# A change to a kernel

A Trainium2 kernel in raw Bass. Each change is traced through the code before it is run; then its result is given, and at the end why.

## The inputs

From the reference program:

~~~python
kernel_name = 'mk_adaln_d2_jaxref_r8_7bc368'
~~~

The reference program's inputs, by name, type and shape:

~~~text
L0_attn_hidden_states: float32 [1, 2048, 128]
L0_attn_q_w: float32 [1024, 128]
L0_attn_k_w: float32 [256, 128]
L0_attn_v_w: float32 [256, 128]
L0_attn_o_w: float32 [128, 1024]
L0_attn_dw_r: float32 [128, 1, 7]
L0_attn_pw_r: float32 [128, 128]
L0_attn_dw_i: float32 [128, 1, 7]
L0_attn_pw_i: float32 [128, 128]
L0_attn_gate_w: float32 [128, 128]
L0_attn_alpha_raw: float32 [1]
L0_ffn_w1_w: float32 [512, 128]
L0_ffn_w1_s: float32 [512]
L0_ffn_w2_w: float32 [512, 128]
L0_ffn_w2_s: float32 [512]
L0_ffn_h1_w: float32 [512, 512]
L0_ffn_h1_s: float32 [512]
L0_ffn_h2_w: float32 [512, 512]
L0_ffn_h2_s: float32 [512]
L0_ffn_w3_w: float32 [128, 512]
L0_ffn_w3_s: float32 [128]
L0_c: float32 [1, 128]
L0_wmod: float32 [128, 768]
L1_attn_qkv_w: float32 [384, 128]
L1_attn_qkv_b: float32 [384]
L1_attn_fc_w: float32 [128, 128]
L1_attn_fc_b: float32 [128]
L1_ffn_rw1: float32 [128, 512]
L1_ffn_rb1: float32 [512]
L1_ffn_rw2: float32 [512, 8]
L1_ffn_rb2: float32 [8]
L1_ffn_W1: float32 [8, 128, 512]
L1_ffn_b1: float32 [8, 512]
L1_ffn_W2: float32 [8, 512, 128]
L1_ffn_b2: float32 [8, 128]
L1_c: float32 [1, 128]
L1_wmod: float32 [128, 768]
~~~

## The kernel

This version passes the check below. Parts that the changes do not touch are left out, as marked.

~~~python
from collections import namedtuple
from contextlib import ExitStack
import numpy as np
import concourse.bass as bass
from concourse import mybir
F32 = mybir.dt.float32
F32R = mybir.dt.float32r
BF16 = mybir.dt.bfloat16
I32 = mybir.dt.int32
ALU = mybir.AluOpType
ACT = mybir.ActivationFunctionType
AX = mybir.AxisListType.X
P = 128
TOK = 2048
NT = TOK // P
TB = TOK // 512
C = 64
NCH = TOK // C
M = C // 2 + 1
KL = 4
NH_ = M - KL
KS = 7
HEADS, KV, HD = 16, 4, 64
FF = 512
FB = FF // P
# ... lines 26 to 29 left out
EXP = 8
SCALE1 = float(D1) ** -0.5
LEAD = 21
CONSTS = [("ident", 128), ("before", 64), ("ones", 128), ("lo_q", 1), ("lo_k", 1), ("one_rows", 1)]
MODS = [("c", 2), ("wmod0", 768), ("wmod1", 768), ("dft", 4 * M), ("idft", 128), ("mask_row", 128),
        ("mask_col", 512)]
SPECTRAL = [("qw", 1024), ("kw", 256), ("vw", 256), ("ow", 1024), ("dw_r", KS), ("dw_i", KS), ("pw_r", 128),
            ("pw_i", 128), ("gate_w", 128), ("alpha", 1)]
FFN = [("w1", 512), ("w2", 512), ("h1", 2048), ("h2", 2048), ("w3", 512), ("s1", 4), ("s2", 4), ("hs1", 4),
# ... lines 39 to 44 left out
SLOTS = 256
# ... lines 46 to 50 left out
ln_z zT_ready hT_ready hT_first hT_second w_first w_second weight_split af_ready ah_ready bh_ready hb_free diag_ready tables bcast_ready bcast_copied dft_ready spec_copied dc_ready qkv_ready q_copied
# ... lines 52 to 56 left out
gains_made x_biased aux_ready zero_set buf_zero index_made index_real moe_consts row_made row_twin rh_ready rh_copied
sc_ready sc_part rw2_ready sc_read pick_step picked gate_exp gate_step prod_made place_ready placed slot_ready sent count_ready tab_step b1_step y_scaled
gtT_ready gtT_copied b2_ready base_ready w_in0 w_in1 w_in2 w_in3 w_in4 read_in0 read_in1
read_in2 read_in3 read_in4 w1_hi w1_lo gT_ready gh_ready hh_ready gl_ready eh_ready eh_copied ey_ready target_ready scaled added0 added1
first_added out_ready out_done""".split()
def adaln_pair(nc, x_in, consts_in, mods_in, spectral_in, ffn_in, attn_in, moe_in, out):
    with ExitStack() as ctx:
        def sb(name, shape, dt=F32, where=ctx, side=None):
            return where.enter_context(nc.sbuf_tensor(name, shape, dt, side=side))
        sem = namedtuple("Semaphores", SEMS)(*[ctx.enter_context(nc.semaphore(n)) for n in SEMS])
        ps = ctx.enter_context(nc.psum_tensor("ps", [P, 8, 512], F32))
        x = sb("x", [P, NT, P])
        idle_s = sb("idle_s", [P, 4])
        z = sb("z", [P, NT, P])
        hT = sb("hT", [P, TOK])
        CW = sb("CW", [P, width(CONSTS)])
        AW = sb("AW", [P, width(ATTN)])
        MW = sb("MW", [P, width(ROUTER)])
        st = sb("st", [P, NT, 6])
        mv = sb("mv", [P, NT, 2])
        ve = sb("ve", [P, NT])
        sd = sb("sd", [P, NT])
        rstd = sb("rstd", [P, NT])
# ... lines 80 to 98 left out
        qb_lo = sb("qb_lo", [P, HG])
        kb_one = sb("kb_one", [P, HG])
        fcbg = sb("fcbg", [P, 1])
        fcb_all = sb("fcb_all", [P, 1])
# ... lines 103 to 110 stand in the diff
        l0 = ExitStack()
        with l0:
            FW = sb("FW", [P, width(FFN)], where=l0)
            spectral = ExitStack()
            with spectral:
                DW = sb("DW", [P, width(MODS)], where=spectral)
                SW = sb("SW", [P, width(SPECTRAL)], where=spectral)
# ... lines 118 to 122 left out
                YT = sb("YT", [P, NT, P], where=spectral)
# ... lines 124 to 136 left out
            hT0 = [sb(f"hT0_{i}", [P, TOK], F32R, where=l0) for i in range(2)]
            w1_ = [sb(f"w1_{i}", [P, 2, FF], F32R, where=l0, side="right") for i in range(2)]
            h1_ = [sb(f"h1_{i}", [P, FB * FF], F32R, where=l0, side="right") for i in range(2)]
# ... lines 140 to 148 left out
        with ExitStack() as queries:
            Qs = sb("Qs", [P, HG, TOK], F32R, where=queries, side="right")
        hT1 = [sb(f"hT1_{i}", [P, TOK], F32R, side="right") for i in range(2)]
        rw1_ = [sb(f"rw1_{i}", [P, FF], F32R, side="right") for i in range(2)]
        OnT = sb("OnT", [P, 2, 512], side="right")
        zx = sb("zx", [P, NT, 2, ROW], side="right")
        rh = sb("rh", [P, 2, FB, 512], side="right")
        sc = sb("sc", [P, NT, EXP], side="right")
        cmp = sb("cmp", [P, 4, EXP, EXP], side="right")
        tie = sb("tie", [P, 4, EXP, EXP], side="right")
        rank = sb("rank", [P, 4, EXP], side="right")
        root = sb("root", [P, 3, 8], side="right")
        rw2p = sb("rw2p", [P, FB, 32], side="right")
        sel = sb("sel", [P, EXP], side="right")
# ... lines 163 to 169 stand in the diff
        l1 = ExitStack()
        with l1:
            Ks = sb("Ks", [P, HG, TOK], F32R, where=l1)
            Qb = sb("Qb", [P, HG, 512], F32R, where=l1)
            V = sb("V", [P, NT, H1 * VW], where=l1)
# ... lines 175 to 183 left out
        with l2:
            top = sb("top", [P, NT], where=l2)
            gs = sb("gs", [P, NT], where=l2)
            gate = sb("gate", [P, NT, EXP], where=l2)
            both_gates = sb("both_gates", [P, NT, 2, EXP], where=l2)
            gate2 = sb("gate2", [P, NT, 2], where=l2)
# ... lines 190 to 199 left out
            expert = sb("expert", [P, TILES], I32, where=l2)
            place = sb("place", [P, TILES], I32, where=l2)
# ... lines 202 to 210 left out
            target = sb("target", [P, 2, 2], I32, where=l2)
            gh = sb("gh", [P, 2, SLOTS], where=l2)
            ghh = sb("ghh", [P, 2, SLOTS], F32R, where=l2)
            ghl = sb("ghl", [P, 2, SLOTS], F32R, where=l2)
            eh = sb("eh", [P, 2, FB, SLOTS], where=l2)
            ye = sb("ye", [P, 2, 2, P], where=l2)
            yin = sb("yin", [P, 2, NT, P], where=l2)
        full, hi = probs[:, 0:4, :], probs[:, 4:8, :].bitcast(F32R)
        def columns(tensor, pack):
            at, views = 0, {}
            for name, n in pack:
                views[name] = tensor[:, at:at + n]
                at += n
            return views
        cw, dw_, sw, fw, aw, mw = (columns(t, p) for t, p in ((CW, CONSTS), (DW, MODS), (SW, SPECTRAL), (FW, FFN),
                                                              (AW, ATTN), (MW, ROUTER)))
        ident = cw["ident"]
        def wide(ap, shape, axis):
            return ap.unsqueeze(axis).broadcast_to(shape)
        def bank(n):
            return ps[:, n, :]
# ... lines 232 to 255 left out
        last_k = 4 * (256 - LEAD + 1)
        def score(n):
            return bank((4, 5, 7)[n % 3] if n < last_k else (3, 4, 5, 7)[n % 4])
        w_in = (sem.w_in0, sem.w_in1, sem.w_in2, sem.w_in3, sem.w_in4)
# ... lines 260 to 266 stand in the diff
        def turned_bank(k, b):
            return ((1, 2, 6, 7), (1, 2, 3, 0))[k - 1][b]
        def up_bank(fb):
            return bank((0, 1, 4, 5)[fb])
        def turn_bank(*what):
            if what == ("turn", 16):
                return 4
            at = turn_at[what]
            return 2 * (at % 2) if at <= last_nat else at % 2
        first_turn = turn_bank("turn", 15)
        last_turn = 1 - first_turn
        def rh_bank(tb, fb):
            return (6, 4, 5, 7)[fb] if tb == 3 else (2, first_turn)[fb % 2]
        def part_bank(tb):
            return 6 if tb == 3 else 2
        def head_bank(b):
            return 5 if b == 3 else first_turn
        def fc_bank(b):
            return (2, last_turn, last_turn, 7)[b]
        tail = (("heads", 0), None, ("fc", 0), ("heads", 1), None, ("fc", 1), ("heads", 2), None, ("fc", 2), None,
# ... lines 287 to 293 stand in the diff
        def wait_turn(engine, *what):
            at = turn_at[what]
            behind = at - 2 if at <= last_nat else at - 1
            if behind >= 0:
# ... lines 298 to 304 left out
        items = [("stack", n) for n in range(20)] + [("value", u) for u in range(NT // 2)] \
# ... lines 306 to 323 left out
        def norm_no(k, t):
            return 1 + [m == k and a <= t < b for m, a, b in norms].index(True)
        def table_no(k, t):
            return 1 + [m == k and a <= t < b for m, a, b in by_table].index(True)
        def rows_made(k, t):
            at = norm_no(k, t) - 1
            return sum(b - a + 1 for _, a, b in norms[:at]) + 2 + t - norms[at][1]
# ... lines 331 to 336 left out
        def _(sp):
# ... lines 338 to 348 left out
            for grp in range(16):
                sp.wait_ge(sem.rows_read, grp + 1)
                for part in range(2):
                    sp.dma_start(Qb[24 + part:P:32, grp % 4, :].bitcast(F32), mT[4 * part:4 * part + 4, :].bitcast(F32)) \
                      .then_inc(sem.mrow_in, 16)
                if 2 <= grp < 13:
                    sp.dma_start(buf_rows[:, 12 * (grp - 2):12 * (grp - 1), :], wide(zeros[:, :], [P, 12, ROW], 1)).then_inc(sem.buf_zero, 16)
            out_tiles = out.rearrange("(t p) d -> p t d", p=P)
            pairs = buf.rearrange("(p q) d -> p q d", q=2)
            sp.wait_ge(sem.tab_step, 13)
# ... lines 359 to 372 left out
            sp.wait_ge(sem.sent, 16 * 2 * NT)
# ... lines 374 to 379 left out
            outputs = yk.rearrange("(c p t) d -> p c t d", c=2, t=NT)
# ... lines 381 to 390 left out
        def _(pool):
            pool.memset(xhi[:, :, :, 0:KS - 1], 0.0).then_inc(sem.zero_set, 1)
            pool.memset(Kp[:, :, :, :], 0.0).then_inc(sem.zero_set, 1)
            pool.memset(zeros[:, :], 0.0).then_inc(sem.zero_set, 1)
            pool.iota(index[:, row_at:row_at + 2 * NT], [[TOK, 2], [1, NT]], base=-2 * TOK, channel_multiplier=NT) \
# ... lines 396 to 402 stand in the diff
            pool.tensor_copy(index_f[:, :], index[:, :]).then_inc(sem.index_real, 1)
            pool.wait_ge(sem.mods_in, 16)
            pool.tensor_copy(mrow[:, :], dw_["mask_row"][0:32, :]).then_inc(sem.mask_ready, 1)
# ... lines 406 to 433 left out
            def split_max(grp):
                at = 3 * grp
# ... lines 436 to 441 left out
                pool.wait_ge(sem.m_step, at + 2)
# ... lines 443 to 466 left out
            pool.tensor_tensor(fcg[:, :], aw["fc"], gb[:, 2, :], ALU.mult).then_inc(sem.gains_made, 1)
            pool.wait_ge(sem.ln_z, rows_made(2, 15))
            pool.wait_ge(sem.zT_ready, TB * 2)
            for b in range(TB):
                part_z, xt = z[:, 4 * b:4 * b + 4, :], x[:, 4 * b:4 * b + 4, :]
                pool.tensor_tensor(part_z, part_z, wide(gb[:, 3, :], [P, 4, P], 1), ALU.mult).then_inc(sem.z_scaled, 1)
                pool.tensor_tensor(xt, xt, wide(gb[:, 4, :], [P, 4, P], 1), ALU.add).then_inc(sem.z_scaled, 1)
                pool.wait_ge(sem.z_scaled, 2 * b + 2)
                pool.tensor_tensor(xt, xt, part_z, ALU.add).then_inc(sem.x_biased, 1)
            for grp in range(1, 16):
# ... lines 477 to 479 left out
                if grp == 13:
                    pool.wait_ge(sem.moe_in, 48)
                    pool.tensor_copy(rw1_[0][:, :], mw["rw1"]).then_inc(sem.weight_split, 1)
                    pool.memset(rw2p[:, :, :], 0.0).then_inc(sem.rw2_ready, 1)
                    pool.wait_ge(sem.weight_split, 6)
                    pool.tensor_tensor(rw1_[1][:, :], mw["rw1"], rw1_[0][:, :].bitcast(F32), ALU.subtract).then_inc(sem.weight_split, 1)
                    pool.wait_ge(sem.rw2_ready, 1)
                    pool.tensor_copy(rw2p[:, :, 0:EXP], mw["rw2"].rearrange("p (f e) -> p f e", e=EXP)).then_inc(sem.rw2_ready, 1)
            pool.wait_ge(sem.index_real, 1)
            for c in range(2):
                pool.tensor_copy(zx[:, :, c, P], index_f[:, row_at + NT * c:row_at + NT * c + NT]).then_inc(sem.row_made, 1)
# ... lines 491 to 493 left out
            for b in range(TB):
                pool.wait_ge(sem.row_twin, b + 1)
                pool.wait_ge(sem.slot_ready, b + 1)
                for t in range(4 * b, 4 * b + 4):
                    for c in range(2):
                        pool.indirect_dma_start(buf[:, :], bass.IndirectOffsetOnAxis(slot[:, t, c:c + 1], 0), zx[:, t, c, :], None,
                                                bounds_check=EXP * TOK - 1, oob_is_err=False).then_inc(sem.sent, 16)
            for i in range(TILES):
                pool.wait_ge(sem.target_ready, i + 1)
                pool.wait_ge(sem.scaled, i + 1)
                for q in range(2):
                    pool.indirect_dma_start(yk[:, :], bass.IndirectOffsetOnAxis(target[:, i % 2, q:q + 1], 0), ye[:, i % 2, q, :], None,
                                            bounds_check=2 * TOK - 1, oob_is_err=False).then_inc(added[i % 2], 16)
        @block_.scalar
        def _(act):
# ... lines 509 to 514 left out
            def ln_std(k, t=0):
                no = norm_no(k, t)
                mine = slice(*norms[no - 1][1:])
                act.wait_ge(sem.ln_var, table_no(k, t))
                act.activation(sd[:, mine], ve[:, mine], ACT.Sqrt).then_inc(sem.ln_std, 1)
            def ln_out(k, b):
                act.wait_ge(sem.zT_ready, TB * (k - 1) + b + 1)
                at = turned_bank(k, b)
                act.activation(hT[:, 512 * b:512 * b + 512], bank(at), ACT.Identity,
                               bias=modv[:, 3 * k:3 * k + 1], scale=cv[:, k:k + 1]).then_inc(sem.hT_ready, 1)
                if k != 2:
                    first = (hT0 if k == 1 else hT1)[0]
                    act.activation(first[:, 512 * b:512 * b + 512], bank(at), ACT.Identity,
                                   bias=modv[:, 3 * k:3 * k + 1], scale=cv[:, k:k + 1]) \
# ... lines 529 to 539 left out
            for n in range(4):
                act.wait_ge(sem.qkv_ready, n + 1)
                act.activation(QT[:, 2 * n:2 * n + 2, :], bank(4 + n).rearrange("p (b n) -> p b n", b=2),
                               ACT.Copy).then_inc(sem.q_copied, 1)
# ... lines 544 to 555 left out
            def low_exp(i):
# ... lines 557 to 559 left out
                for b in range(G4):
                    act.activation(Pn[:, i % 4, b, :], ps[:, low_bank[i % 4], b * P:b * P + P], ACT.Exp,
                                   bias=sneg[:, i % 4, b:b + 1], scale=float(HD) ** -0.5,
# ... lines 563 to 565 left out
            for i, (ri, j) in enumerate(groups):
                act.wait_ge(sem.pT_ready, i + 1)
                act.activation(PT[:, i % 2, :], bank(2 + i % 2), ACT.Copy).then_inc(sem.pT_copied, 1)
# ... lines 569 to 578 left out
            for b in range(4):
                act.wait_ge(sem.yT_ready, b + 1)
                act.activation(YT[:, 4 * b:4 * b + 4, :], tiles4(bank(1 + b)), ACT.Copy).then_inc(sem.yT_copied, 1)
            act.activation(idle_s[:, 0:1], cw["ones"][:, 0:1], ACT.Sqrt).then_inc(sem.tables, 1)
            ln_std(1)
            ln_out(1, 0)
            act.activation(idle_s[:, 1:2], cw["ones"][:, 0:1], ACT.Tanh).then_inc(sem.tables, 1)
            act.wait_ge(sem.vec, 19)
            def ffn_gates(tb, then=None):
                def first_part(fb):
                    act.wait_ge(sem.af_ready, 4 * tb + fb + 1)
                    act.activation(act_a[0][:, fb, :], af[:, fb % 2, :], ACT.Copy).then_inc(sem.ah_ready, 1)
# ... lines 591 to 599 left out
            def gains():
                act.wait_ge(sem.bcast_ready, 5)
                act.activation(gb[:, 0:4, :], ps[:, 7, :].rearrange("p (n d) -> p n d", n=4), ACT.Copy).then_inc(sem.bcast_copied, 1)
                act.activation(gb[:, 4, :], ps[:, 6, 0:P], ACT.Copy).then_inc(sem.bcast_copied, 1)
            def split_h2():
                act.activation(h2_[0][:, :], fw["h2"], ACT.Copy).then_inc(sem.weight_split, 1)
# ... lines 606 to 634 left out
            act.activation(idle_s[:, 2:3], cw["ones"][:, 0:1], ACT.Sqrt).then_inc(sem.tables, 1)
# ... lines 636 to 639 left out
            def stack(n):
# ... lines 641 to 644 left out
                act.activation(hi[:, n % 4, :], bank(item_bank("stack", n)), ACT.Identity, bias=(kb_lo, qb_lo)[kq][:, hg:hg + 1],
                               scale=cw[("lo_k", "lo_q")[kq]]).then_inc(sem.kq_hi, 1)
                if n >= early:
                    act.activation(full[:, n % 4, :], bank(item_bank("stack", n)), ACT.Identity,
                                   bias=(kb_one, aw["qb1"])[kq][:, hg:hg + 1]).then_inc(sem.kq_full, 1)
            def value_tiles(u):
# ... lines 651 to 653 left out
                act.activation(V[:, 2 * u:2 * u + 2, :].rearrange("p t (h w) -> p t h w", w=VW)[:, :, :, 0:D1],
                               bank(item_bank("value", u)).rearrange("p (t h w) -> p t h w", t=2, w=VW)[:, :, :, 0:D1],
                               ACT.Copy).then_inc(sem.v_copied, 1)
            def copy_max_rows(grp):
# ... lines 658 to 660 left out
                act.activation(mT[:, :], ps[0:8, turn_bank("rows", grp), :], ACT.Copy).then_inc(sem.rows_read, 1)
            def exps(s):
                if s % 16 == (rows_kt + 1) % 16 and 0 < s < 240:
                    copy_max_rows(s // 16 + 1)
                for g in range(G4):
                    if s % 16 == 2 and g == 0 and s > 16:
                        act.wait_ge(sem.pv_ready, 16 * (s // 16))
                        act.activation(U[:, :], bank(6), ACT.Copy).then_inc(sem.u_copied, 1)
# ... lines 669 to 680 left out
            act.activation(idle_s[:, 3:4], cw["ones"][:, 0:1], ACT.Exp).then_inc(sem.tables, 1)
            for part_ in range(2 * LEAD):
                for kind, n in between(part_):
                    (stack if kind == "stack" else value_tiles)(n)
                if part_ == 37:
                    copy_max_rows(0)
            for s in range(256):
# ... lines 688 to 707 stand in the diff
                    act.wait_ge(sem.gl_ready, i - 1)
                act.activation(gh[:, i % 2, :], ps[:, 6 + i % 2, 0:SLOTS], ACT.Identity, bias=modv[:, 9:10], scale=cv[:, 3:4]) \
                   .then_inc(sem.gh_ready, 1)
                if i > 1:
                    act.wait_ge(sem.eh_ready, 4 * (i - 1))
                act.activation(ghh[:, i % 2, :], ps[:, 6 + i % 2, 0:SLOTS], ACT.Identity, bias=modv[:, 9:10], scale=cv[:, 3:4]) \
                   .then_inc(sem.hh_ready, 1)
            def hidden(i):
# ... lines 716 to 719 left out
                for fb in range(FB):
                    act.wait_ge(sem.eh_ready, 4 * i + fb + 1)
                    act.activation(eh[:, i % 2, fb, :], up_bank(fb)[:, 0:SLOTS], ACT.Relu, bias=b1[:, i, fb:fb + 1]) \
# ... lines 723 to 734 left out
            for tb in range(TB):
# ... lines 736 to 738 left out
                act.activation(gtT[:, tb % 2, :], ps[0:8, 6 + tb % 2, :], ACT.Copy).then_inc(sem.gtT_copied, 1)
# ... lines 740 to 745 left out
        def _(pe):
# ... lines 747 to 819 left out
            pe.matmul(ps[:, 3, 0:1], aw["fc"], vcol[:, :], start=True, stop=True).then_inc(sem.vbias_ready, 1)
# ... lines 821 to 839 left out
            def unread(to, count):
                for _ in range(count):
                    pe.matmul(bank(to), ident, aw["kw1"], start=True, stop=True)
# ... lines 843 to 948 left out
            def turn_outputs(grp):
                pe.wait_ge(sem.u_copied, grp)
                wait_turn(pe, "turn", grp)
                for qt in range(4):
                    last = pe.transpose(ps[:, turn_bank("turn", grp), qt * P:qt * P + P], U[:, qt * P:qt * P + P], ident)
                last.then_inc(sem.bank_ready, 1)
# ... lines 955 to 979 left out
            def heads(b):
                if 0 < b < 3:
                    pe.wait_ge(sem.oT_copied, b)
                elif b == 3:
                    pe.wait_ge(sem.bank_read, reads[-1])
                for i in range(4):
                    last = pe.transpose(ps[:, head_bank(b), i * P:i * P + P], z[:, 4 * b + i, :], ident)
                last.then_inc(sem.oT_ready, 1)
            def fc(b):
                pe.wait_ge(sem.oT_copied, b + 1)
                pe.wait_ge(sem.gains_made, 1)
                if b == 1:
                    pe.wait_ge(sem.rows_read, 16)
                if 0 < b < 3:
                    pe.wait_ge(sem.aux_ready, b)
                for i in range(4):
                    last = pe.matmul(ps[:, fc_bank(b), i * P:i * P + P], OnT[:, b % 2, i * P:i * P + P], fcg[:, :],
                                     start=True, stop=True)
                last.then_inc(sem.fc_ready, 1)
            def turn_z(b):
# ... lines 1000 to 1004 left out
                if 0 < b:
                    pe.wait_ge(sem.rh_copied, 5 * b - 1)
# ... lines 1007 to 1009 left out
            def router(tb, fb):
                pe.wait_ge(sem.weight_split, 7)
                pe.wait_ge(sem.hT_second, TB + tb + 1)
                if tb < 3 and fb > 1:
                    pe.wait_ge(sem.rh_copied, 5 * tb + fb - 1)
                elif tb and fb == 0:
                    pe.wait_ge(sem.rh_copied, 5 * tb)
                elif tb == 0 and fb == 1:
                    pe.wait_ge(sem.bank_read, turn_read("turn", 15))
                three(bank(rh_bank(tb, fb)), both(rw1_, every, slice(fb * P, fb * P + P)), both(hT1, every, cols(tb, 512)),
                      True, True).then_inc(sem.rh_ready, 1)
            def scores_turned(tb):
                pe.wait_ge(sem.rh_copied, 5 * tb + 4)
                pe.wait_ge(sem.rw2_ready, 2)
                for fb in range(FB):
                    last = pe.matmul(ps[32 * fb:32 * fb + 32, part_bank(tb), :], rw2p[:, fb, :], rh[:, tb % 2, fb, :],
                                     start=True, stop=True, skip_group_check=True)
                last.then_inc(sem.sc_part, 1)
            def router_scores(tb):
                pe.wait_ge(sem.rh_copied, 5 * tb + 5)
                pe.wait_ge(sem.moe_consts, 3)
                if tb:
                    pe.wait_ge(sem.prod_made, tb)
                else:
                    pe.wait_ge(sem.aux_ready, 3)
                for qt in range(4):
                    last = pe.matmul(ps[:, last_turn, qt * EXP:qt * EXP + EXP], partT[:, qt * P:qt * P + P], sel[:, :],
# ... lines 1037 to 1054 stand in the diff
                    if n == 1 or 5 < n < 14:
                        keep_warm()
                    return
                stage, b = tail[n][0:2]
                if stage == "heads":
                    heads(b)
                elif stage == "fc":
                    fc(b)
                elif stage == "turn_z":
                    turn_z(b)
                elif stage == "router":
                    router(b, tail[n][2])
                elif stage == "scores_turned":
                    scores_turned(b)
                elif stage == "scores":
                    router_scores(b)
                else:
                    places(b)
            def step(s):
# ... lines 1074 to 1076 left out
                def scores(g):
# ... lines 1078 to 1087 left out
                scores(0)
                if 0 < s <= 256 - LEAD:
                    nat(s - 1 + LEAD, 1)
                scores(1)
# ... lines 1092 to 1099 left out
                scores(2)
                if s < 256 - LEAD:
                    nat(s + LEAD, 0)
                scores(3)
# ... lines 1104 to 1111 left out
                if kt == turn_kt and s > 16:
                    if s // 16 == 15:
                        pe.wait_ge(sem.hT_ready, TB * 2 + 1)
                    turn_outputs(s // 16)
                if kt == rows_kt and s < 240:
                    max_rows(s // 16 + 1)
            for n in range(early):
                if n == 2:
                    pe.wait_ge(sem.w3_scaled, TB)
                if n == 4:
                    unread(0, 1)
# ... lines 1123 to 1126 left out
            unread(0, 3)
# ... lines 1128 to 1136 left out
            unread(item_bank("stack", len(stacks) - 4), 3)
            pe.wait_ge(sem.kq_full, len(stacks) - early)
            pe.wait_ge(sem.v_copied, NT // 2)
            keep_busy(2)
            for s in range(256):
                step(s)
            for s in (254, 255):
# ... lines 1144 to 1169 stand in the diff
                    pe.wait_ge(sem.gtT_copied, tb - 1)
                else:
                    pe.wait_ge(sem.hh_ready, TILES)
                    pe.wait_ge(sem.gh_ready, TILES)
# ... lines 1174 to 1176 left out
            def bias_sums(tb):
                pe.wait_ge(sem.gtT_copied, tb + 1)
                pe.wait_ge(sem.moe_consts, 2)
                pe.wait_ge(sem.eh_copied, 4 * TILES)
                if tb > 1:
                    pe.wait_ge(sem.base_ready, tb - 1)
                for qt in range(4):
                    last = pe.matmul(ps[:, 4 + tb % 2, qt * P:qt * P + P], gtT[:, tb % 2, qt * P:qt * P + P], eb2g[:, :],
# ... lines 1185 to 1191 stand in the diff
                pe.wait_ge(read_in[i % 5], 16 * (i // 5 + 1))
                if i > 1:
                    pe.wait_ge(sem.hh_ready, i - 1)
                for q in range(2):
                    last = pe.transpose(ps[:, 6 + i % 2, q * P:q * P + P], gz[:, i % 5, q, 0:P], ident)
                last.then_inc(sem.gT_ready, 1)
            def up(i):
                pe.wait_ge(sem.w1_lo, i + 1)
                pe.wait_ge(sem.gl_ready, i + 1)
                for fb in range(FB):
                    if i:
                        pe.wait_ge(sem.eh_copied, 4 * (i - 1) + fb + 1)
                    at = slice(fb * P, fb * P + P)
                    three(up_bank(fb)[:, 0:SLOTS], (w1h[:, i % 2, at], w1l[:, i % 2, at]), (ghh[:, i % 2, :], ghl[:, i % 2, :]), True, True) \
# ... lines 1206 to 1216 left out
            pe.wait_ge(sem.rh_copied, 5 * TB)
# ... lines 1218 to 1220 left out
            pe.wait_ge(sem.tab_step, 1)
# ... lines 1222 to 1235 left out
        def _(dve):
# ... lines 1237 to 1247 left out
            def inverse(k, t=0):
                no = norm_no(k, t)
                mine = slice(*norms[no - 1][1:])
                dve.wait_ge(sem.ln_std, table_no(k, t))
                dve.reciprocal(rstd[:, mine], sd[:, mine]).then_inc(sem.ln_z, 1)
                dve.wait_ge(sem.ln_z, rows_made(k, norms[no - 1][1]) - 1)
            def normal(k, first, last):
                for t in range(first, last):
                    to = z[:, t, :] if k < 3 else zx[:, t, 0, 0:P]
# ... lines 1257 to 1311 left out
            def low_top(i):
# ... lines 1313 to 1315 left out
                dve.tensor_reduce(smax[:, p, :], s4, AX, ALU.max).then_inc(sem.s_max, 1)
# ... lines 1317 to 1338 left out
            dve.tensor_reduce(vcol[:, :], vdiag[:, :], AX, ALU.add).then_inc(sem.vbias_step, 1)
# ... lines 1340 to 1361 left out
            for n in range(4):
# ... lines 1363 to 1365 left out
                dve.scalar_tensor_tensor(
                    out=tmp, in0=ps[:, 4 + n, 0:16 * NH_].rearrange("p (c f) -> p c f", f=NH_), scalar=gv[:, 0:1],
                    in1=wide(g_sb[:, c], [P, 16, NH_], 2), op0=ALU.mult, op1=ALU.mult).then_inc(sem.pw_step, 1)
                dve.wait_ge(sem.pw_step, n + 1)
                keep = NH_ - ri
                to = M + KL - 1 if ri else KL
# ... lines 1372 to 1387 left out
            dve.tensor_scalar(kb_lo[:, :], aw["kb1"], cw["lo_k"], None, ALU.mult).then_inc(sem.vec, 1)
            dve.wait_ge(sem.vec, 16)
            dve.tensor_scalar(qb_lo[:, :], aw["qb1"], cw["lo_q"], None, ALU.mult).then_inc(sem.vec, 1)
            dve.wait_ge(sem.vec, 17)
            dve.tensor_scalar(kb_one[:, :], aw["kb1"], cw["one_rows"], None, ALU.add).then_inc(sem.vec, 1)
# ... lines 1393 to 1482 left out
            def maxima(k, pair):
                at = turn_bank("nat", k, pair)
                dve.wait_ge(sem.bank_ready, turn_at["nat", k, pair] + 1)
                dve.tensor_reduce(mx[:, k // 16 % 2, k % 16 // 4, k % 4, 2 * pair:2 * pair + 2], ps[:, at:at + 2, :],
                                  AX, ALU.max).then_inc(sem.bank_read, 1)
            def maximum(grp):
# ... lines 1489 to 1491 left out
                dve.tensor_reduce(mn[:, :].rearrange("p (q g) -> p q g", g=G4),
                                  mx[:, grp % 2, :, :, :].rearrange("p q c g -> p q g c"), AX, ALU.max) \
                   .then_inc(sem.m_top, 1)
            def normalise(grp):
# ... lines 1496 to 1501 left out
                to = z[:, cols(block, 4), hg * 32:hg * 32 + 32].rearrange("p q (g w) -> p q g w", w=D1)
                dve.tensor_tensor(to, turned[:, :, :, 0:D1], wide(rden[:, :, :], [P, 4, G4, D1], 3), ALU.mult) \
# ... lines 1504 to 1532 left out
                    dve.memset(bank(6), 0.0).then_inc(sem.u_zero, 1)
                step(s)
            dve.wait_ge(sem.index_real, 1)
# ... lines 1536 to 1541 stand in the diff
                    dve.wait_ge(sem.fc_ready, b - 1)
                dve.tensor_copy(OnT[:, b % 2, :], bank(head_bank(b))).then_inc(sem.oT_copied, 1)
            def residual(b):
                dve.wait_ge(sem.fc_ready, b + 1)
# ... lines 1546 to 1551 left out
            def root_inverse(first, last, at):
# ... lines 1553 to 1556 left out
                dve.wait_ge(sem.root_step, at + 2)
                dve.tensor_scalar(y.bitcast(I32), root[:, 0, 0:w_].bitcast(I32), -0.5, 1597463007.0, ALU.mult, ALU.add) \
                   .then_inc(sem.root_step, 1)
                for n in range(3):
                    dve.wait_ge(sem.root_step, at + 3 + 3 * n)
                    dve.tensor_tensor(root[:, 2, 0:w_], y, y, ALU.mult).then_inc(sem.root_step, 1)
                    dve.wait_ge(sem.root_step, at + 4 + 3 * n)
                    dve.tensor_tensor(root[:, 2, 0:w_], root[:, 2, 0:w_], root[:, 1, 0:w_], ALU.mult).then_inc(sem.root_step, 1)
                    dve.wait_ge(sem.root_step, at + 5 + 3 * n)
# ... lines 1566 to 1568 left out
            def twin(b):
                dve.wait_ge(sem.ln_z, rows_made(3, 4 * b + 3))
                dve.tensor_copy(zx[:, 4 * b:4 * b + 4, 1, 0:P], zx[:, 4 * b:4 * b + 4, 0, 0:P]).then_inc(sem.row_twin, 1)
# ... lines 1572 to 1575 left out
            def both_parts(b):
                block = slice(512 * b, 512 * b + 512)
                dve.wait_ge(sem.hT_ready, TB * 2 + b + 1)
                dve.tensor_copy(hT1[0][:, block], hT[:, block]).then_inc(sem.hT_first, 1)
                dve.wait_ge(sem.hT_first, TB + b + 1)
# ... lines 1581 to 1588 stand in the diff
            def parts_copied(tb):
                if tb:
                    dve.wait_ge(sem.sc_ready, tb)
                dve.wait_ge(sem.sc_part, tb + 1)
                dve.tensor_copy(partT[:, :], bank(part_bank(tb))).then_inc(sem.rh_copied, 1)
            def biased(tb):
                mine = cols(tb, 4)
                dve.wait_ge(sem.sc_ready, tb + 1)
                dve.tensor_tensor(sc[:, mine, :], ps[:, last_turn, 0:4 * EXP].rearrange("p (q e) -> p q e", e=EXP),
                                  wide(mw["rb2"], [P, 4, EXP], 1), ALU.add).then_inc(sem.sc_read, 1)
            def compared(tb):
                at, ranks, mine = 7 * tb, [P, 4, EXP, EXP], cols(tb, 4)
                dve.wait_ge(sem.sc_read, tb + 1)
                other, own = wide(sc[:, mine, :], ranks, 2), wide(sc[:, mine, :], ranks, 3)
                dve.tensor_tensor(cmp[:, :, :, :], other, own, ALU.is_gt).then_inc(sem.pick_step, 1)
                dve.tensor_tensor(tie[:, :, :, :], other, own, ALU.is_equal).then_inc(sem.pick_step, 1)
                dve.wait_ge(sem.pick_step, at + 2)
                earlier = wide(cw["before"].rearrange("p (e j) -> p e j", e=EXP), ranks, 1)
                dve.tensor_tensor(tie[:, :, :, :], tie[:, :, :, :], earlier, ALU.mult).then_inc(sem.pick_step, 1)
                dve.wait_ge(sem.pick_step, at + 3)
                dve.tensor_tensor(cmp[:, :, :, :], cmp[:, :, :, :], tie[:, :, :, :], ALU.add).then_inc(sem.pick_step, 1)
            def ranked(tb):
                at, mine = 7 * tb, cols(tb, 4)
                dve.wait_ge(sem.pick_step, at + 4)
# ... lines 1613 to 1620 stand in the diff
            def slots(tb):
                mine = cols(tb, 4)
                dve.wait_ge(sem.pick_step, 7 * (tb + 1))
                dve.wait_ge(sem.place_ready, tb + 1)
                to = ps[:, last_turn, 0:4 * EXP].rearrange("p (q e) -> p q e", e=EXP)
                dve.tensor_tensor(prod[:, :, :, :], chosen[:, mine, :, :], wide(to, [P, 4, 2, EXP], 2), ALU.mult).then_inc(sem.prod_made, 1)
                dve.wait_ge(sem.prod_made, tb + 1)
                dve.tensor_reduce(slot_f[:, :, :], prod[:, :, :, :], AX, ALU.add).then_inc(sem.placed, 1)
                dve.wait_ge(sem.placed, tb + 1)
                dve.tensor_copy(slot[:, mine, :], slot_f[:, :, :]).then_inc(sem.slot_ready, 1)
# ... lines 1631 to 1636 left out
            turned(2)
            normal(3, 0, 4)
            residual(2)
            block_stats(1)
# ... lines 1641 to 1647 stand in the diff
            root_inverse(4, 12, 11)
            relu(0, 2)
            normal(3, 4, 8)
            relu(0, 3)
            parts_copied(0)
            modulated(1)
            both_parts(1)
            biased(0)
            normal(3, 8, 12)
            relu(1, 0)
            relu(1, 1)
# ... lines 1659 to 1685 stand in the diff
            compared(2)
            both_parts(3)
            ranked(2)
            twin(3)
            slots(2)
            parts_copied(3)
            biased(3)
            compared(3)
            ranked(3)
# ... lines 1695 to 1701 stand in the diff
            dve.tensor_tensor(tri[:, :, :], wide(tiles_of[:, :], [P, EXP, EXP], 1),
                              cw["before"].rearrange("p (e j) -> p e j", e=EXP), ALU.mult).then_inc(sem.tab_step, 1)
            dve.wait_ge(sem.tab_step, 3)
            dve.tensor_reduce(starts[:, :], tri[:, :, :], AX, ALU.add).then_inc(sem.tab_step, 1)
            dve.wait_ge(sem.tab_step, 4)
            dve.tensor_tensor(ends[:, :], starts[:, :], tiles_of[:, :], ALU.add).then_inc(sem.tab_step, 1)
            dve.wait_ge(sem.tab_step, 5)
            numbers = index_f[:, tile_at:tile_at + TILES]
            dve.tensor_tensor(past[:, :, :], wide(ends[:, :], [P, TILES, EXP], 1), wide(numbers, [P, TILES, EXP], 2),
                              ALU.is_le).then_inc(sem.tab_step, 1)
            dve.wait_ge(sem.tab_step, 6)
            dve.tensor_reduce(expert_f[:, :], past[:, :, :], AX, ALU.add).then_inc(sem.tab_step, 1)
            dve.tensor_tensor(past_tiles[:, :, :], past[:, :, :], wide(tiles_of[:, :], [P, TILES, EXP], 1), ALU.mult) \
               .then_inc(sem.tab_step, 1)
            dve.wait_ge(sem.tab_step, 8)
            dve.tensor_reduce(first_f[:, :], past_tiles[:, :, :], AX, ALU.add).then_inc(sem.tab_step, 1)
            dve.wait_ge(sem.tab_step, 9)
            dve.tensor_tensor(first_f[:, :], numbers, first_f[:, :], ALU.subtract).then_inc(sem.tab_step, 1)
            dve.wait_ge(sem.tab_step, 10)
            dve.scalar_tensor_tensor(out=place_f[:, :], in0=expert_f[:, :], scalar=8.0, in1=first_f[:, :],
                                     op0=ALU.mult, op1=ALU.add).then_inc(sem.tab_step, 1)
            dve.wait_ge(sem.tab_step, 11)
            dve.tensor_scalar(place[:, :], place_f[:, :], 8.0 * EXP, None, ALU.min).then_inc(sem.tab_step, 1)
            dve.tensor_scalar(expert[:, :], expert_f[:, :], EXP - 1.0, None, ALU.min).then_inc(sem.tab_step, 1)
            def weights(i):
# ... lines 1727 to 1731 left out
                dve.tensor_tensor(w1l[:, i % 2, :], w[:, i % 5, 0, :], w1h[:, i % 2, :].bitcast(F32), ALU.subtract) \
                   .then_inc(sem.w1_lo, 1)
# ... lines 1734 to 1740 left out
            def b1_table():
                dve.wait_ge(sem.tab_step, 7)
                dve.tensor_tensor(own_expert[:, :, :], wide(expert_f[:, :], [P, TILES, EXP], 2),
                                  wide(index_f[:, tile_at:tile_at + EXP], [P, TILES, EXP], 1), ALU.is_equal).then_inc(sem.b1_step, 1)
                dve.wait_ge(sem.b1_step, 1)
                dve.tensor_tensor(b1_parts[:, :, :, :], wide(own_expert[:, :, :], [P, TILES, FB, EXP], 2),
                                  wide(mw["eb1"].rearrange("p (e f) -> p f e", f=FB), [P, TILES, FB, EXP], 1), ALU.mult).then_inc(sem.b1_step, 1)
                dve.wait_ge(sem.b1_step, 2)
                dve.tensor_reduce(b1[:, :, :], b1_parts[:, :, :, :], AX, ALU.add).then_inc(sem.b1_step, 1)
            def gates(part_):
                if part_ == 0:
                    dve.tensor_reduce(top[:, :], sc[:, :, :], AX, ALU.max).then_inc(sem.gate_step, 1)
                    dve.wait_ge(sem.gate_step, 1)
                    dve.tensor_tensor(sc[:, :, :], sc[:, :, :], wide(top[:, :], [P, NT, EXP], 2), ALU.subtract).then_inc(sem.gate_step, 1)
                elif part_ == 1:
                    dve.wait_ge(sem.gate_exp, 1)
                    dve.tensor_tensor(gate[:, :, :], gate[:, :, :], picks[:, :, :], ALU.mult).then_inc(sem.gate_step, 1)
                    dve.wait_ge(sem.gate_step, 3)
                    dve.tensor_reduce(gs[:, :], gate[:, :, :], AX, ALU.add).then_inc(sem.gate_step, 1)
                elif part_ == 2:
# ... lines 1761 to 1763 left out
                    dve.tensor_tensor(gate[:, :, :], gate[:, :, :], wide(gs[:, :], [P, NT, EXP], 2), ALU.mult).then_inc(sem.gate_step, 1)
# ... lines 1765 to 1768 left out
                else:
                    dve.wait_ge(sem.prod_made, 6)
                    dve.tensor_reduce(gate2[:, :, :], both_gates[:, :, :, :], AX, ALU.add).then_inc(sem.gate_step, 1)
# ... lines 1772 to 1776 left out
            for i in range(TILES):
# ... lines 1778 to 1782 left out
                dve.tensor_scalar(target[:, i % 2, :], gz[:, i % 5, :, P], float(2 * TOK), None, ALU.add).then_inc(sem.target_ready, 1)
                dve.wait_ge(sem.ey_ready, i + 1)
                dve.tensor_tensor(ye[:, i % 2, :, :], ps[:, 2 + i % 2, 0:SLOTS].rearrange("p (q d) -> p q d", q=2),
                                  wide(gb[:, 1, :], [P, 2, P], 1), ALU.mult).then_inc(sem.scaled, 1)
# ... lines 1787 to 1825 left out
        "before": np.tile(np.tril(np.ones((EXP, EXP)), -1).reshape(1, -1), (P, 1)),
# ... lines 1827 to 1835 left out
    for part in range(3):
# ... lines 1837 to 1890 left out
~~~

## The check

Each version is built for the chip and then run in the instruction-level simulator with its race detector on. The run must end, and the outputs must be finite and agree with the reference within bounds. A version can fail by a data race, a semaphore race, a deadlock, NaN or inf, wrong values, a read of memory that it has not written, or a refusal by the build. The simulator fills memory that was never written with NaN and refuses most reads of bytes that still belong to an earlier tile.

## Change 1, to the kernel above

~~~diff
--- before.py
+++ after.py
@@ -103,8 +103,8 @@
         vdiag = sb("vdiag", [P, P])
         vcol = sb("vcol", [P, 1])
         zeros = sb("zeros", [P, ROW])
-        index = sb("index", [P, 201], I32)
-        index_f = sb("index_f", [P, 201])
+        index = sb("index", [P, 265], I32)
+        index_f = sb("index_f", [P, 265])
         lower = sb("lower", [P, P])
         buf = nc.dram_tensor("buf", (P * ROW, ROW), F32).ap()
         yk = nc.dram_tensor("yk", (2 * TOK, P), F32).ap()
@@ -163,7 +163,7 @@
         partT = sb("partT", [P, 512], side="right")
         chosen = sb("chosen", [P, NT, 2, EXP], side="right")
         picks = sb("picks", [P, NT, EXP], side="right")
-        part = sb("part", [P, TB, EXP], side="right")
+        upto = sb("upto", [P, NT + 1, EXP], side="right")
         prod = sb("prod", [P, 4, 2, EXP], side="right")
         slot_f = sb("slot_f", [P, 4, 2], side="right")
         slot = sb("slot", [P, NT, 2], I32, side="right")
@@ -260,7 +260,7 @@
         read_in = (sem.read_in0, sem.read_in1, sem.read_in2, sem.read_in3, sem.read_in4)
         added = (sem.added0, sem.added1)
         tiles_read = [(TILES + 4 - n) // 5 for n in range(5)]
-        row_at, choice_at, tile_at, limit_at, base_at, lower_at = 0, 32, 34, 57, 65, 73
+        row_at, choice_at, tile_at, base_at, lower_at, limit_at = 0, 32, 34, 65, 73, 201
         w1_at = width(MOE[:4])
         b1_at, w2_at, b2_at = width(MOE[:5]), width(MOE[:6]), width(MOE[:7])
         experts = moe_in[:, w1_at:w1_at + 2 * (w2_at - w1_at)].rearrange("p (k c) -> p k c", k=2)
@@ -287,7 +287,7 @@
                 ("turn_z", 0), None, None, None, ("router", 0, 0), ("router", 0, 1), None, ("router", 0, 2), None,
                 ("router", 0, 3), None, ("scores_turned", 0), ("turn_z", 1), None, ("scores", 0), None,
                 ("router", 1, 0), ("router", 1, 1), None, ("router", 1, 2), None, ("places", 0), ("router", 1, 3),
-                None, ("scores_turned", 1), ("turn_z", 2), None, ("scores", 1), None, None)
+                None, ("scores_turned", 1), ("turn_z", 2), None, None, ("scores", 1), None)
         reads = [sum(t[0] != "rows" for t in turns[:i + 1]) for i in range(len(turns))]
         def turn_read(*what):
             return reads[turn_at[what]]
@@ -396,7 +396,7 @@
                 .then_inc(sem.index_made, 1)
             pool.iota(index[:, choice_at:choice_at + 2], [[1, 2]], base=0, channel_multiplier=0).then_inc(sem.index_made, 1)
             pool.iota(index[:, tile_at:tile_at + TILES], [[1, TILES]], base=0, channel_multiplier=0).then_inc(sem.index_made, 1)
-            pool.iota(index[:, limit_at:limit_at + 8], [[SLOTS, 8]], base=0, channel_multiplier=0).then_inc(sem.index_made, 1)
+            pool.iota(index[:, limit_at:limit_at + 64], [[TOK, EXP], [SLOTS, 8]], base=0, channel_multiplier=0).then_inc(sem.index_made, 1)
             pool.iota(index[:, base_at:base_at + EXP], [[TOK, EXP]], base=0, channel_multiplier=0).then_inc(sem.index_made, 1)
             pool.iota(index[:, lower_at:lower_at + P], [[1, P]], base=0, channel_multiplier=-1).then_inc(sem.index_made, 1)
             pool.wait_ge(sem.index_made, 6)
@@ -688,20 +688,25 @@
                 if s == 2:
                     act.wait_ge(sem.kq_done, len(stacks))
                 exps(s)
-            act.activation(idle_s[:, 0:1], cw["ones"][:, 0:1], ACT.Sqrt).then_inc(sem.tables, 1)
             act.wait_ge(sem.pv_ready, 256)
             act.activation(U[:, :], bank(6), ACT.Copy).then_inc(sem.u_copied, 1)
+            act.activation(idle_s[:, 0:1], cw["ones"][:, 0:1], ACT.Sqrt).then_inc(sem.tables, 1)
+            def relu(tb, fb):
+                act.wait_ge(sem.rh_ready, 4 * tb + fb + 1)
+                act.activation(rh[:, tb % 2, fb, :], bank(rh_bank(tb, fb)), ACT.Relu, bias=mw["rb1"][:, fb:fb + 1]) \
+                   .then_inc(sem.rh_copied, 1)
+            act.wait_ge(sem.sc_part, 1)
+            for fb in range(FB):
+                relu(2, fb)
             ln_std(3, 12)
+            act.wait_ge(sem.sc_part, 3)
+            act.wait_ge(sem.sc_ready, 2)
+            act.activation(partT[:, :], bank(part_bank(2)), ACT.Copy).then_inc(sem.rh_copied, 1)
             act.wait_ge(sem.zT_ready, TB * 3)
             act.activation(hT[:, 512 * 3:512 * 4], bank(first_turn), ACT.Identity, bias=modv[:, 9:10], scale=cv[:, 3:4]) \
                .then_inc(sem.hT_ready, 1)
-            act.wait_ge(sem.sc_part, 2)
             for fb in range(FB):
-                act.wait_ge(sem.rh_ready, 13 + fb)
-                if fb == 0:
-                    act.wait_ge(sem.rh_copied, 15)
-                act.activation(rh[:, 1, fb, :], bank(rh_bank(3, fb)), ACT.Relu, bias=mw["rb1"][:, fb:fb + 1]) \
-                   .then_inc(sem.rh_copied, 1)
+                relu(3, fb)
             def modulate(i):
                 act.wait_ge(sem.gT_ready, i + 1)
                 if i > 1:
@@ -1037,18 +1042,12 @@
                                      start=True, stop=True)
                 last.then_inc(sem.sc_ready, 1)
             def places(tb):
-                pe.wait_ge(sem.index_real, 1)
                 pe.wait_ge(sem.sc_read, tb + 1)
-                pe.wait_ge(sem.picked, tb + 1)
+                pe.wait_ge(sem.picked, 4 * tb + 1)
                 to = ps[:, last_turn, 0:4 * EXP].rearrange("p (q e) -> p q e", e=EXP)
-                pe.matmul(to, cw["ones"][0:1, :], wide(index_f[0:1, base_at:base_at + EXP], [1, 4, EXP], 1),
-                          start=True, stop=False, skip_group_check=True)
-                for q in range(3):
-                    pe.matmul(to[:, q + 1:4, :], cw["ones"], wide(picks[:, 4 * tb + q, :], [P, 3 - q, EXP], 1),
-                              start=False, stop=False, skip_group_check=True)
-                for b in range(tb):
-                    pe.matmul(to, cw["ones"], wide(part[:, b, :], [P, 4, EXP], 1), start=False, stop=False, skip_group_check=True)
-                pe.matmul(to, lower[:, :], picks[:, 4 * tb:4 * tb + 4, :], start=False, stop=True,
+                pe.matmul(to, lower[:, :], picks[:, 4 * tb:4 * tb + 4, :], start=True, stop=False, skip_group_check=True)
+                pe.wait_ge(sem.picked, 4 * tb + 4)
+                pe.matmul(to, cw["ones"], upto[:, 4 * tb:4 * tb + 4, :], start=False, stop=True,
                           skip_group_check=True).then_inc(sem.place_ready, 1)
             def ahead(n):
                 if tail[n] is None:
@@ -1144,26 +1143,27 @@
                 for half in range(2):
                     values(s, half)
             router(2, 0)
+            turn_outputs(16)
+            places(1)
+            heads(3)
             router(2, 1)
-            turn_outputs(16)
-            heads(3)
+            fc(3)
             router(2, 2)
-            places(1)
-            fc(3)
             router(2, 3)
             scores_turned(2)
+            pe.wait_ge(sem.rh_copied, 14)
             turn_z(3)
             router_scores(2)
-            for fb in range(FB):
-                if fb == 2:
-                    places(2)
-                router(3, fb)
+            router(3, 0)
+            router(3, 1)
+            places(2)
+            router(3, 2)
+            router(3, 3)
             scores_turned(3)
             router_scores(3)
             places(3)
-            for b in range(TB):
-                last = pe.matmul(ps[:, 2, 0:EXP], cw["ones"], part[:, b, :], start=(b == 0), stop=(b == TB - 1))
-            last.then_inc(sem.count_ready, 1)
+            pe.wait_ge(sem.picked, NT)
+            pe.matmul(ps[:, 2, 0:EXP], cw["ones"], upto[:, NT, :], start=True, stop=True).then_inc(sem.count_ready, 1)
             def turn_gates(tb):
                 pe.wait_ge(sem.gate_step, 5)
                 if tb > 1:
@@ -1185,7 +1185,9 @@
                                      start=True, stop=True)
                 last.then_inc(sem.b2_ready, 1)
             pe.wait_ge(sem.tab_step, 1)
-            unread(3, 8)
+            unread(3, 4)
+            pe.wait_ge(sem.w1_lo, 1)
+            unread(3, 5)
             pe.wait_ge(sem.sc_read, TB)
             pe.wait_ge(sem.prod_made, TB)
             def turn_rows(i):
@@ -1536,6 +1538,7 @@
             dve.tensor_scalar(lower[:, :], index_f[:, lower_at:lower_at + P], 0.0, None, ALU.is_gt).then_inc(sem.moe_consts, 1)
             dve.tensor_tensor(eb2g[:, :], mw["eb2"][0:EXP, :], gb[0:EXP, 1, :], ALU.mult).then_inc(sem.moe_consts, 1)
             dve.tensor_reduce(sel[:, :], ident.rearrange("p (f w) -> p w f", w=32)[:, 0:EXP, :], AX, ALU.add).then_inc(sem.moe_consts, 1)
+            dve.tensor_scalar(upto[:, 0, :], index_f[:, base_at:base_at + EXP], 1.0 / P, None, ALU.mult).then_inc(sem.moe_consts, 1)
             def turned(b):
                 dve.wait_ge(sem.oT_ready, b + 1)
                 if b > 1:
@@ -1581,8 +1584,6 @@
                 dve.tensor_tensor(hT1[1][:, block], hT[:, block], hT1[0][:, block].bitcast(F32), ALU.subtract) \
                    .then_inc(sem.hT_second, 1)
             def relu(tb, fb):
-                if tb > 1 and fb == 0:
-                    dve.wait_ge(sem.sc_part, tb - 1)
                 dve.wait_ge(sem.rh_ready, 4 * tb + fb + 1)
                 dve.tensor_scalar(rh[:, tb % 2, fb, :], bank(rh_bank(tb, fb)), mw["rb1"][:, fb:fb + 1], 0.0, ALU.add, ALU.max) \
                    .then_inc(sem.rh_copied, 1)
@@ -1613,8 +1614,14 @@
                 dve.tensor_reduce(rank[:, :, :], cmp[:, :, :, :], AX, ALU.add).then_inc(sem.pick_step, 1)
                 dve.wait_ge(sem.pick_step, at + 5)
                 dve.tensor_scalar(picks[:, mine, :], rank[:, :, :], 2.0, None, ALU.is_lt).then_inc(sem.pick_step, 1)
-                dve.wait_ge(sem.pick_step, at + 6)
-                dve.tensor_reduce(part[:, tb, :], picks[:, mine, :].rearrange("p q e -> p e q"), AX, ALU.add).then_inc(sem.picked, 1)
+                for q in range(4):
+                    if q:
+                        dve.wait_ge(sem.picked, 4 * tb + q)
+                    else:
+                        dve.wait_ge(sem.pick_step, at + 6)
+                        dve.wait_ge(sem.picked, 4 * tb)
+                    dve.tensor_tensor(upto[:, 4 * tb + q + 1, :], upto[:, 4 * tb + q, :], picks[:, 4 * tb + q, :], ALU.add) \
+                       .then_inc(sem.picked, 1)
                 dve.tensor_tensor(chosen[:, mine, :, :], wide(rank[:, :, :], [P, 4, 2, EXP], 2),
                                   index_f[:, choice_at:choice_at + 2].unsqueeze(1).unsqueeze(3).broadcast_to([P, 4, 2, EXP]),
                                   ALU.is_equal).then_inc(sem.pick_step, 1)
@@ -1641,7 +1648,6 @@
             modulated(0)
             both_parts(0)
             block_stats(2)
-            twin(0)
             normalise(15)
             relu(0, 0)
             relu(0, 1)
@@ -1659,27 +1665,23 @@
             compared(0)
             ranked(0)
             relu(1, 2)
-            twin(1)
+            twin(0)
             relu(1, 3)
             slots(0)
+            twin(1)
             parts_copied(1)
             modulated(2)
             both_parts(2)
+            twin(2)
             biased(1)
             compared(1)
             ranked(1)
-            twin(2)
-            relu(2, 0)
-            relu(2, 1)
             normalise(16)
+            slots(1)
             turned(3)
-            relu(2, 2)
-            slots(1)
             residual(3)
             block_stats(3)
             variance(3, 12)
-            relu(2, 3)
-            parts_copied(2)
             inverse(3, 12)
             normal(3, 12, 16)
             biased(2)
@@ -1695,7 +1697,7 @@
             slots(3)
             dve.wait_ge(sem.count_ready, 1)
             dve.tensor_tensor(over[:, :, :], wide(ps[:, 2, 0:EXP], [P, EXP, 8], 2),
-                              wide(index_f[:, limit_at:limit_at + 8], [P, EXP, 8], 1), ALU.is_gt).then_inc(sem.tab_step, 1)
+                              index_f[:, limit_at:limit_at + 64].rearrange("p (e j) -> p e j", j=8), ALU.is_gt).then_inc(sem.tab_step, 1)
             dve.wait_ge(sem.tab_step, 1)
             dve.tensor_reduce(tiles_of[:, :], over[:, :, :], AX, ALU.add).then_inc(sem.tab_step, 1)
             dve.wait_ge(sem.tab_step, 2)
~~~

### Trace

1. Hunks.
- H1: `index`, `index_f` grow from 201 to 265 columns.
- H2: `part` [P,4,8] becomes `upto` [P,17,8], right side.
- H3: `limit_at` moves from 57 to 201.
- H4: tail entry ("scores",1) moves one slot later.
- H5: limit iota writes 64 values, e*TOK + j*SLOTS.
- H6: ACT takes relu(2,·) and the partT copy of block 2; `rh_copied`, `sc_part`, `sc_ready`; the wait `rh_copied` 15 goes.
- H7: `places` becomes two matmuls; waits `picked` 4tb+1, 4tb+4.
- H8: PE order after step 255; new wait `rh_copied` 14; count from `upto[:, NT]`.
- H9: `unread(3,4)`, wait `w1_lo` 1, `unread(3,5)`.
- H10: DVE writes `upto[:,0,:]`, a fourth `moe_consts` increment.
- H11: DVE relu loses its `sc_part` wait.
- H12: `ranked` builds `upto`, four `picked` increments per block.
- H13, H14: DVE order; relu(2,·), parts_copied(2) removed.
- H15: `over` compares against 64 limits.

2. Indices and values. Limits fill 201..264, lower fills 73..200. Columns 57..64 are now unwritten (tile numbers end at 34+TILES; the old layout gives TILES ≤ 23). `pool.tensor_copy(index_f[:, :], index[:, :])` reads all 265 columns. Does it read never-written bytes? No printed line writes `index[:, 57:65]`: the six iotas cover 0..31, 32..33, 34..34+TILES-1, 65..72, 73..200 and 201..264. The three memsets target `xhi`, `Kp`, `zeros`. In the old layout the limit iota filled exactly 57..64, and 201 was fully covered. The copy therefore reads eight columns that hold the NaN fill, as int32 bits. The conversion to fp32 yields a finite number from the integer pattern, and no later line reads `index_f[:, 57:65]`, so the outputs do not depend on them. The read itself is of memory not written under this name; `index` is allocated in the outer scope before l0, so the bytes belong to no earlier tile. The check lists a read of memory not written as a failure; this stands as a finding.

3. Arithmetic. upto[0] = e*2048/128 = 16e per partition; ones-matmul over 128 partitions gives 2048e, exact. upto[t] adds the picks of tiles before t, so place = lower·picks + base + earlier tiles, as before. The count is 2048e + count_e, compared `is_gt` with 2048e + 256j: the same test. The values hold.

4. PSUM flags in `places`. The first matmul has start=True over all 32 columns and 128 partitions, the second adds on set bits. The Trainium skill, PSUM page, states that matmuls complete in program order, so `place_ready` on the second covers both.

5. `picked`. Block 0: q=0 waits pick_step 6 and picked 0, increments to 1; PE's wait for picked 1 thus implies picks are written. Is `upto[:,0]` ordered before its DVE read? The write increments `moe_consts` to 4; PE waits only 3. DVE increments come from one FIFO engine. The DVE later waits `pick_step` on instructions issued after the write, and the DVE queue is strict FIFO; the read comes dozens of instructions later. Whether the detector credits this is not printed; completion of later DVE instructions was waited on, which closes it on the chip. PE's places(0) reads upto[0..3] after picked 4. Last block: picked 13, 16; count waits 16 = NT. Waits on `moe_consts` 2 and 3 keep their meaning.

6. `rh_copied` counts. DVE: relu(0,0..3) 1..4, parts_copied(0) 5, relu(1,·) 6..9, parts_copied(1) 10. ACT: relu(2,·) 11..14, partT 15, relu(3,·) 16..19; DVE parts_copied(3) 20. Can ACT increment before DVE's tenth? relu(2,0) waits `rh_ready` 9, router(2,0) waits `rh_copied` 10. Ordered. ACT's 15 precedes 16 in ACT order, and router(3,0) waits 15. parts_copied(3) waits sc_part 4, behind scores_turned(3), which waits 19. The sequence is single-valued.

7. Banks for block 2. router(2,0) writes bank 2 after 10; router(2,1) writes first_turn after heads(3), which uses bank 5. first_turn was read by relu(1,3) (count 9) and modulated(2); router(2,0) waits hT_second 7, after both_parts(2). router(2,2) waits 11, router(2,3) waits 12. scores_turned(2) writes bank 2 after 14. turn_z(3) writes first_turn after 14. ACT's partT write waits sc_part 3 and sc_ready 2, so router_scores(1) has read partT. `rh[:,0]` is overwritten after sc_part 1. `rh[:,1]` by relu(3,·): ACT has already waited sc_part 3, which covers the removed wait for 2.

8. Banks 4, 5, 6, 7. turn_outputs(16) writes bank 4 after u_copied 16 and wait_turn, whose body is left out. heads(3) waits the last `bank_read`, i.e. normalise(16). fc(3) writes bank 7; router(3,3) rewrites it after hT_second 8, behind residual(3). router(3,0) writes bank 6 after U's copy, earlier on ACT than count 15. Count matmul writes bank 2 after router_scores(2) waited 15.

9. Deadlock. PE: router(2,0), turn_outputs(16), places(1) needing sc_read 2 and picked 8. DVE reaches biased(1), ranked(1) with sc_ready 2 from the tail; twin(2) needs normal(3,8,12), done earlier. normalise(16) then slots(1), turned(3) needs heads(3). ACT: relu(2,1) waits router(2,1) after heads(3); fc(3) needs turned(3); router(2,2), (2,3) need only ACT. ln_std(3,12) needs variance(3,12) after fc(3). ACT's partT copy needs scores_turned(2), free of turn_z(3). turn_z(3) needs normal(3,12,16) after ln_std. router_scores(2) waits prod_made 2 from slots(1). DVE: biased(2), both_parts(3) needs ACT's hT write after turn_z(3); places(2) needs ranked(2). No cycle forms.

10. H9: PE waits `w1_lo` 1 from `weights(0)`. Where weights(0) is called, and its waits, are left out. `up(0)` already waits the same count later; a dependence of weights(0) on PE work after this point is not visible. Bank 3 writes by `unread` precede the expert outputs in PE order.

11. last_turn bank: places(1) writes after sc_read 2; its previous reader slots(0) precedes biased(1) on DVE. router_scores(2) waits prod_made 2. Closed.

12. Weighing. Semaphore counts, banks and values close. The one certain irregularity is the whole-tensor copy over `index[:, 57:65]`, which nothing writes any more; it runs near the start of the Pool stream. If the simulator only fills such bytes and lets the read through, the data never reach an output and the version passes. The forecast is a refused read of unwritten memory at `pool.tensor_copy(index_f[:, :], index[:, :])`.

Verdict before the run: it reads memory that it has not written, or goes out of bounds (chance of passing: 30 in 100).

### Result

The version read memory that it had not written, or went out of bounds.

~~~text
RuntimeError: Attempt to read data for sbuf tensor index (id: 44) accessed memory that's partially uninitialized
~~~

## Trying a fix

Step 2 found this fault. The message's tensor `index` is the partly uninitialized one: `limit_at` moved from 57 to 201, so `index[:, 57:65]` lost its only writer, while `index_f[:, :]` is still copied from all of `index`. A repair must close that gap; packing the later sections down also drops eight unused columns.

~~~diff
--- before.py
+++ after.py
@@ -104,6 +104,6 @@
         vcol = sb("vcol", [P, 1])
         zeros = sb("zeros", [P, ROW])
-        index = sb("index", [P, 265], I32)
-        index_f = sb("index_f", [P, 265])
+        index = sb("index", [P, 257], I32)
+        index_f = sb("index_f", [P, 257])
         lower = sb("lower", [P, P])
         buf = nc.dram_tensor("buf", (P * ROW, ROW), F32).ap()
@@ -261,5 +261,5 @@
         added = (sem.added0, sem.added1)
         tiles_read = [(TILES + 4 - n) // 5 for n in range(5)]
-        row_at, choice_at, tile_at, base_at, lower_at, limit_at = 0, 32, 34, 65, 73, 201
+        row_at, choice_at, tile_at, base_at, lower_at, limit_at = 0, 32, 34, 57, 65, 193
         w1_at = width(MOE[:4])
         b1_at, w2_at, b2_at = width(MOE[:5]), width(MOE[:6]), width(MOE[:7])
~~~

The full copy passed before the change, so the tile numbers end exactly at 57. Base values now fill 57 to 64, `lower` 65 to 192 and the limits 193 to 256, which covers all 257 columns without overlap. Every printed use goes through the names. Both tensors shrink by eight columns. The remaining risk is a fault hidden until now, such as the ordering of `upto[:, 0, :]` before its first read or the new engine orders. Chance of passing: 76 in 100.

The patched version passed the check.

The run confirms that the packed layout is fully written and that the checker met no second fault; the patched version was not run on a chip. The patch cures the fault and gives up nothing of the change. The forecast's 57 is the exclusive end: the tile numbers fill 34 to 56, and 57 is the first base column. The definition of `TILES` is left out, so this end was inferred from the layout and the earlier pass. The ordering of `upto[:, 0, :]` and the engine orders were not tested alone.

## Why change 1 failed

The rule comes from the message: a `tensor_copy` whose read covers unwritten bytes is refused, whether or not the values are used later. The whole-tensor copy stood in the earlier kernel too, where the eight-value limit iota at `limit_at` = 57 filled the columns between the tile numbers and `base_at`.

By the printed code only the checker objects: the stale words would be copied into `index_f[:, 57:65]`, which no printed use reads. On a chip this was not run.

The trace in hindsight. The forecast was right. Step 2 decided it, and that part holds: it listed the columns of each iota and found 57..64 unwritten under the whole-tensor copy.

The result settles the doubt in step 12: the simulator refuses the read, it does not merely fill the bytes. The patched version's pass with 257 columns bears out TILES = 23, where step 2 had only "TILES ≤ 23".

The patch alters only sizes and offsets and it passed, so the simulator raised nothing on the open points of step 5 (`upto[:,0]` ordering) and step 10 (`w1_lo`). Steps 8 and 10 rested on left-out lines, as did step 9's waits in `turn_z`; step 2 spoke of printed writers and could not rule out a left-out one. The trace named no second fault.

To carry over. When a change moves or resizes one field of a packed table that is filled piece by piece and then copied whole, lay the written column ranges against the tensor's width and look for any gap, first at the field's old place.
